# Switching the attention and FFN kernel to its general eight-round path, with register-valued semaphore waits on the Vector engine set apart from the instructions that follow

A Trainium2 kernel in raw Bass, reviewed for correctness before it was run.

## The reference

~~~python
import numpy as np
import jax
import jax.numpy as jnp
def _softmax(x, axis=-1):
    return jax.nn.softmax(x, axis=axis)
def _gelu(x):
    return jax.nn.gelu(x, approximate=True)
def _silu(x):
    return jax.nn.silu(x)
def _sigmoid(x):
    return jax.nn.sigmoid(x)
def _layernorm(x, axis=-1, eps=1e-05):
    m = jnp.mean(x, axis=axis, keepdims=True)
    v = jnp.var(x, axis=axis, keepdims=True)
    return (x - m) / jnp.sqrt(v + eps)
def _scatter_add(tgt, idx, src, axis=0):
    return tgt.at[idx].add(src)
def _segment_sum(src, seg, n):
    return jax.ops.segment_sum(src, seg, n)
kernel_name = 'mk_adaln_ffn_d1_seqx_r4_333706'
def setup_inputs(seed: int=0):
    np.random.seed(seed)
    _w = jnp.asarray
    def _rec_inputs():
        import jax
        import jax.numpy as jnp
        _rk = jax.random.key(seed)
        x = -0.0002928 + 1 * jax.random.normal(jax.random.fold_in(_rk, 1), (8, 512, 256), jnp.float32)
        _lenS = 512 - jax.random.randint(jax.random.fold_in(_rk, 7), (8,), 0, max(1, 512 // 4) + 1, jnp.int32)
        _lenS2 = 512 - jax.random.randint(jax.random.fold_in(_rk, 8), (8,), 0, max(1, 512 // 4) + 1, jnp.int32)
        fside_16xSxS_0 = -5.72187e-05 + 0.999849 * jax.random.normal(jax.random.fold_in(_rk, 11), (16, 512, 512), jnp.float32)
        cond_64 = -0.0265395 + 0.99382 * jax.random.normal(jax.random.fold_in(_rk, 13), (8, 64), jnp.float32)
        _validS = jnp.arange(512)[None, :] < _lenS[:, None]
        _validS2 = jnp.arange(512)[None, :] < _lenS2[:, None]
        _causal = jnp.tril(jnp.ones((512, 512), dtype=bool))
        mask_BxS_bk0 = jnp.logical_not(jnp.broadcast_to(_validS[:, :], (8, 512)))
        return (x, fside_16xSxS_0, cond_64, mask_BxS_bk0)
    x, fside_16xSxS_0, cond_64, mask_BxS_bk0 = _rec_inputs()
    def _L0_cond_setup():
        import jax, jax.numpy as jnp
        import numpy as np
        B, N, DIM, H, DH = (2, 512, 256, 16, 64)
        INNER = H * DH
        EPS = 1e-05
        def layernorm(x, g):
            mean = jnp.mean(x, axis=-1, keepdims=True)
            var = jnp.var(x, axis=-1, keepdims=True)
            return (x - mean) * jax.lax.rsqrt(var + EPS) * g
        key = jax.random.key(seed)
        ks = jax.random.split(key, 10)
        x = jax.random.normal(ks[0], (B, N, DIM), dtype=jnp.float32)
        attn_bias = jax.random.normal(ks[1], (H, N, N), dtype=jnp.float32)
        mask = jax.random.randint(ks[2], (B, N), 0, 2).astype(bool)
        g_in = jnp.ones((DIM,), dtype=jnp.float32)
        null_attn_bias = jax.random.normal(ks[3], (H,), dtype=jnp.float32)
        null_kv = jax.random.normal(ks[4], (2, DH), dtype=jnp.float32)
        Wq = jax.random.normal(ks[5], (DIM, INNER), dtype=jnp.float32) * 0.02
        Wkv = jax.random.normal(ks[6], (DIM, 2 * DH), dtype=jnp.float32) * 0.02
        Wo = jax.random.normal(ks[7], (INNER, DIM), dtype=jnp.float32) * 0.02
        g_out = jnp.ones((DIM,), dtype=jnp.float32)
        return {'x': x, 'attn_bias': attn_bias, 'mask': mask, 'g_in': g_in, 'null_attn_bias': null_attn_bias, 'null_kv': null_kv, 'Wq': Wq, 'Wkv': Wkv, 'Wo': Wo, 'g_out': g_out}
    _L0_cond_all = _L0_cond_setup()
    _L0_cond_in = {k: v for k, v in _L0_cond_all.items() if k in ('g_in', 'null_attn_bias', 'Wq', 'Wkv', 'Wo', 'g_out')}
    del _L0_cond_all
    def _L0_ffn_setup():
        import jax, jax.numpy as jnp
        import numpy as np
        key = jax.random.key(seed)
        ks = jax.random.split(key, 5)
        B, S, D_in, D_out, E, R = (4, 256, 256, 256, 8, 16)
        x = jax.random.normal(ks[0], (B, S, D_in), dtype=jnp.float32)
        weight = jax.random.normal(ks[1], (D_out, D_in), dtype=jnp.float32) / np.sqrt(D_in)
        gate_w = jax.random.normal(ks[2], (E, D_in), dtype=jnp.float32) / np.sqrt(D_in)
        lora_U = jax.random.normal(ks[3], (E, R, D_in), dtype=jnp.float32) / np.sqrt(D_in)
        lora_V = jax.random.normal(ks[4], (E, D_out, R), dtype=jnp.float32) / np.sqrt(R)
        return {'x': x, 'weight': weight, 'gate_w': gate_w, 'lora_U': lora_U, 'lora_V': lora_V}
    _L0_ffn_all = _L0_ffn_setup()
    _L0_ffn_in = {k: v for k, v in _L0_ffn_all.items() if k in ('weight', 'gate_w', 'lora_U', 'lora_V')}
    del _L0_ffn_all
    return {'x': x, 'fside_16xSxS_0': fside_16xSxS_0, 'cond_64': cond_64, 'mask_BxS_bk0': mask_BxS_bk0, 'L0_cond_g_in': _L0_cond_in['g_in'], 'L0_cond_null_attn_bias': _L0_cond_in['null_attn_bias'], 'L0_cond_Wq': _L0_cond_in['Wq'], 'L0_cond_Wkv': _L0_cond_in['Wkv'], 'L0_cond_Wo': _L0_cond_in['Wo'], 'L0_cond_g_out': _L0_cond_in['g_out'], 'L0_ffn_weight': _L0_ffn_in['weight'], 'L0_ffn_gate_w': _L0_ffn_in['gate_w'], 'L0_ffn_lora_U': _L0_ffn_in['lora_U'], 'L0_ffn_lora_V': _L0_ffn_in['lora_V']}
def reference(x, fside_16xSxS_0, cond_64, mask_BxS_bk0, L0_cond_g_in, L0_cond_null_attn_bias, L0_cond_Wq, L0_cond_Wkv, L0_cond_Wo, L0_cond_g_out, L0_ffn_weight, L0_ffn_gate_w, L0_ffn_lora_U, L0_ffn_lora_V):
    import jax
    import jax.numpy as jnp
    def _L0_cond_ref(x, attn_bias, mask, g_in, null_attn_bias, null_kv, Wq, Wkv, Wo, g_out):
        import jax, jax.numpy as jnp
        import numpy as np
        B, N, DIM, H, DH = (2, 512, 256, 16, 64)
        INNER = H * DH
        EPS = 1e-05
        def layernorm(x, g):
            mean = jnp.mean(x, axis=-1, keepdims=True)
            var = jnp.var(x, axis=-1, keepdims=True)
            return (x - mean) * jax.lax.rsqrt(var + EPS) * g
        b, n, _ = x.shape
        scale = DH ** (-0.5)
        xn = layernorm(x, g_in)
        q = (xn @ Wq).reshape(b, n, H, DH).transpose(0, 2, 1, 3) * scale
        kv = xn @ Wkv
        k, v = (kv[..., :DH], kv[..., DH:])
        nk = jnp.broadcast_to(null_kv[0], (b, 1, DH))
        nv = jnp.broadcast_to(null_kv[1], (b, 1, DH))
        k = jnp.concatenate([nk, k], axis=1)
        v = jnp.concatenate([nv, v], axis=1)
        sim = jnp.einsum('bhid,bjd->bhij', q, k)
        null_col = jnp.broadcast_to(null_attn_bias[:, None, None], (H, n, 1))
        bias = jnp.concatenate([null_col, attn_bias], axis=-1)
        sim = sim + bias
        neg = -jnp.finfo(sim.dtype).max
        j = n + 1
        causal_mask = jnp.triu(jnp.ones((n, j), dtype=bool), k=j - n + 1)
        sim = jnp.where(causal_mask, neg, sim)
        mask_p = jnp.pad(mask, ((0, 0), (1, 0)), constant_values=True)
        sim = jnp.where(mask_p[:, None, None, :], sim, neg)
        attn = jax.nn.softmax(sim, axis=-1)
        out = jnp.einsum('bhij,bjd->bhid', attn, v)
        out = out.transpose(0, 2, 1, 3).reshape(b, n, INNER)
        out = out @ Wo
        return layernorm(out, g_out)
    def _L0_ffn_ref(x, weight, gate_w, lora_U, lora_V):
        import jax, jax.numpy as jnp
        import numpy as np
        scaling = 1.0 / lora_U.shape[1]
        B, S, D_in = x.shape
        xt = x.reshape(-1, D_in)
        gate = jax.nn.softmax(xt @ gate_w.T, axis=-1)
        base = xt @ weight.T
        t = jnp.einsum('nh,erh->ner', xt, lora_U)
        lora = jnp.einsum('ne,eor,ner->no', gate, lora_V, t)
        out = base + scaling * lora
        return out.reshape(B, S, -1)
    x = x + _L0_ffn_ref(_L0_cond_ref(x, fside_16xSxS_0, mask_BxS_bk0, L0_cond_g_in, L0_cond_null_attn_bias, cond_64, L0_cond_Wq, L0_cond_Wkv, L0_cond_Wo, L0_cond_g_out), L0_ffn_weight, L0_ffn_gate_w, L0_ffn_lora_U, L0_ffn_lora_V)
    return x
_drawn_inputs = setup_inputs
def setup_inputs(seed=0):
    import zlib
    import numpy as np
    out = dict(_drawn_inputs(seed))
    spreads = {'L0_cond_g_in': (1.0, 0.2), 'L0_cond_g_out': (1.0, 0.2)}
    factors = {}
    for name, (base, spread) in spreads.items():
        noise = np.random.default_rng([zlib.crc32(name.encode()), seed]).standard_normal(out[name].shape)
        drawn = base * np.exp(spread * noise) if base else spread * noise
        out[name] = jnp.asarray(drawn.astype(out[name].dtype))
    for name, factor in factors.items():
        out[name] = (out[name] * factor).astype(out[name].dtype)
    return out
~~~

## The kernel before

This version passed the check below.

~~~python
from contextlib import ExitStack
import concourse.bass as bass
from concourse import mybir
ALU = mybir.AluOpType
ACT = mybir.ActivationFunctionType
AX = mybir.AxisListType
F32 = mybir.dt.float32
BF16 = mybir.dt.bfloat16
U8 = mybir.dt.uint8
I32 = mybir.dt.int32
P = 128
B, N, D = 8, 512, 256
H, DH = 16, 64
INNER = H * DH
DC = D // P
MC = INNER // P
QT = N // P
E, R = 8, 16
EPS = 1e-5
SCALE = DH ** -0.5
FAR = 1e30
FW = D + E * R + E
PART = 4
TAIL = ((0, "out"), (1, "norm"), (2, "ffn"), (2, "gate"), (3, "lora"), (3, "store"))
class Layout:
    def __init__(self, late):
        self.late = late
        self.rounds = 1 if late else B
        self.preps = 2 if late else 1
        self.tiles = PART * self.preps
        self.nk = [P if late else P * (t + 1) for t in range(self.tiles)]
        self.k0 = [P * (t % PART) if late else 0 for t in range(self.tiles)]
        self.units = []
        for t in range(self.tiles):
            per = {P: 4, 2 * P: 2}.get(self.nk[t], 1)
            self.units += [(t, h, per) for h in range(0, H, per)]
        self.nu = len(self.units)
        self.first_side = 1 if late else 0
        self.sides = self.tiles + self.first_side
        last = {}
        for u, (t, h, per) in enumerate(self.units):
            last[t, h // 8] = u + 3
        self.side = {}
        def put(step, piece):
            self.side.setdefault(step, []).append(piece)
        if late:
            for k, name in TAIL:
                put(k, (name, -1, 0))
        for t in range(self.tiles):
            for hf in range(2):
                put(last[t, hf] - 1, ("den", t, hf))
                put(last[t, hf], ("ctx", t, hf))
                put(last[t, hf] + 1, ("turn", t, hf))
            for k, name in TAIL:
                put(last[t, 1] + 2 + k, (name, t, 0))
        self.steps = max(self.side) + 1
        order = ["out", "norm", "ffn", "gate", "lora", "store", "den", "ctx", "turn"]
        for pieces in self.side.values():
            pieces.sort(key=lambda x: (x[1], order.index(x[0]), x[2]))
def attention_ffn(nc, x_d, bias_d, cond_d, mask_d, g_in_d, nb_d, wq_d, wkv_d, wo_d, g_out_d,
                  w_d, gate_d, u_d, v_d, out_d):
    ctx = ExitStack()
    with ctx:
        def sb(name, shape, dt=F32):
            return ctx.enter_context(nc.sbuf_tensor(name, shape, dt))
        def bank(name):
            return ctx.enter_context(nc.psum_tensor(name, [P, 512], F32))
        def sem(name):
            return ctx.enter_context(nc.semaphore(name))
        x_all = sb("x_all", [P, B, QT, D])
        ident = sb("ident", [P, P])
        wq = sb("wq", [P, DC, INNER])
        wkk = sb("wkk", [P, DC, P])
        wvn = sb("wvn", [P, DC, DH + H])
        wo = sb("wo", [P, MC, D])
        wcat = sb("wcat", [P, DC, FW])
        vcat = sb("vcat", [P, D])
        g_in = sb("g_in", [P, DC])
        g_out = sb("g_out", [P, DC])
        null_k = sb("null_k", [P, DH])
        null_v = sb("null_v", [P, DH])
        null_vt = sb("null_vt", [P, 1])
        null_ctx = sb("null_ctx", [P, P])
        null_bias = sb("null_bias", [P, H])
        y_null = sb("y_null", [P, D])
        pick = sb("pick", [P, P], BF16)
        mask_far = sb("mask_far", [P, B, N], BF16)
        xn = sb("xn", [P, PART, D])
        xn_t = sb("xn_t", [P, DC, N])
        q_all = sb("q_all", [P, MC, N])
        kt_all = sb("kt_all", [P, 2, N])
        v_all = sb("v_all", [P, 2, PART, DH])
        ns_all = sb("ns_all", [P, 2, PART, H])
        scores = sb("scores", [P, 3, 512])
        probs = sb("probs", [P, 3, 512])
        probs_t = sb("probs_t", [P, 2, 512])
        attn = sb("attn", [P, 2, 512])
        null_part = sb("null_part", [P, 2, 512])
        attn_t = sb("attn_t", [P, MC, P])
        xt = sb("xt", [P, D])
        xt_t = sb("xt_t", [P, DC, P])
        tg = sb("tg", [P, E * R])
        tg_t = sb("tg_t", [P, P])
        stat = sb("stat", [P, PART, 6])
        mv = sb("mv", [P, PART, 2])
        rstd = sb("rstd", [P, PART])
        half = sb("half", [P, PART])
        neg_max = sb("neg_max", [P, 2, H])
        sums = sb("sums", [P, 2, H])
        small = sb("small", [P, 5, 2, 8])
        ostat = sb("ostat", [P, 6])
        omv = sb("omv", [P, 2])
        orstd = sb("orstd", [P, 1])
        gate_s = sb("gate_s", [P, 4, E])
        big = sb("big", [P, H * P * (1 + 2 + 3 + 4)])
        starts = [0, H * P, 3 * H * P, 6 * H * P]
        bias_all = [big[:, s:s + H * P * (j + 1)].rearrange("p (h k) -> p h k", h=H)
                    for j, s in enumerate(starts)]
        o = [0]
        def carve(n):
            o[0] += n
            return big[:, o[0] - n:o[0]]
        bias_late = carve(H * P).rearrange("p (h k) -> p h k", h=H)
        q_late = carve(MC * N).rearrange("p (m n) -> p m n", m=MC)
        kt_late = carve(2 * N).rearrange("p (e n) -> p e n", e=2)
        w_raw = carve(2 * D).rearrange("p (o d) -> p o d", o=2)
        u_raw = carve(D)
        gate_raw = carve(D)
        v_raw = carve(2 * E * R).rearrange("p (o n) -> p o n", o=2)
        wkv_raw = carve(DC * P).rearrange("p (c n) -> p c n", c=DC)
        wqk = carve(DC * INNER).rearrange("p (c h e) -> p c h e", c=DC, h=H)
        mask_raw = carve(B * N // 4).bitcast(U8).rearrange("p (b n) -> p b n", b=B)
        s_bank = [bank("s_bank0"), bank("s_bank1")]
        t_bank = [bank("t_bank0"), bank("t_bank1")]
        c_bank = [bank("c_bank0"), bank("c_bank1")]
        x_bank = bank("x_bank")
        m_bank = bank("m_bank")
        q_banks = s_bank + t_bank
        NAMES = """x_late_in x_rest_in wq_in wkv_in small_in mask_in bias_in wo_in ffn_in
            ident_zero ident_ready consts_ready wq_scaled wkk_ready wqk_ready null_q_ready bias_neg
            bias_ready mask_ready ffn_ps0 ffn_ps1 wcat_ready vcat_ps vcat_ready null_ctx_ready
            stats_done mv_done var_done rstd_done xn_done xnt_ps xnt_dve xnt_act k_ps kt_done v_ps v_done
            q_ps q_act q_dve s_ps scores_done exp_done t_ps probs_t_done pv_done
            delta_done p0_done den_done rden_done p0n_done null_part_done attn_mul_done attn_done
            attn_t_ps attn_t_done o_ps ostat_done omv_done ovar_done orstd_done xt_done xtt_ps xtt_done
            f_ps gmax_done gexp_done grec_done gate_done tg_done tgt_ps tgt_done y_ps y_done rest_done
            stored""".split()
        s = {n: sem(n) for n in NAMES}
        def at(r, per, n):
            return r * per + n
        def q_of(p):
            return q_late if p else q_all
        def kt_of(p):
            return kt_late if p else kt_all
        block = ctx.enter_context(nc.Block())
        def sp_setup(eng):
            eng.dma_start(x_all[:, :, QT - 1, :],
                          x_d[:, (QT - 1) * P:, :].rearrange("b p d -> p b d")).then_inc(s["x_late_in"], 16)
            eng.dma_start(wkv_raw, wkv_d.rearrange("(c p) n -> p c n", c=DC)).then_inc(s["wkv_in"], 16)
            eng.dma_start(wq[:, :, :], wq_d.rearrange("(c p) n -> p c n", c=DC)).then_inc(s["wq_in"], 16)
            eng.dma_start(bias_late, bias_d[:, (QT - 1) * P:, (QT - 1) * P:]
                          .rearrange("h p k -> p h k")).then_inc(s["bias_in"], 16)
            for b in range(B):
                eng.dma_start(x_all[:, b, 0:QT - 1, :],
                              x_d[b, 0:(QT - 1) * P, :].rearrange("(t p) d -> p t d", p=P)).then_inc(s["x_rest_in"], 16)
        def act_setup_dma(eng):
            with nc.allow_non_contiguous_dma("gains and the null value, one word a partition"):
                eng.dma_start(g_in[:, :], g_in_d.rearrange("(c p) -> p c", c=DC)).then_inc(s["small_in"], 16)
                eng.dma_start(g_out[:, :], g_out_d.rearrange("(c p) -> p c", c=DC)).then_inc(s["small_in"], 16)
                for e in range(2):
                    eng.dma_start(null_vt[e * DH:(e + 1) * DH, :], cond_d[1:2, :].rearrange("a p -> p a")).then_inc(s["small_in"], 16)
            eng.dma_start(null_k[:, :], cond_d[0:1, :].to_broadcast((P, DH))).then_inc(s["small_in"], 16)
            eng.dma_start(null_v[:, :], cond_d[1:2, :].to_broadcast((P, DH))).then_inc(s["small_in"], 16)
            eng.dma_start(null_bias[:, :], nb_d.rearrange("(a h) -> a h", a=1).to_broadcast((P, H))).then_inc(s["small_in"], 16)
            eng.dma_start(mask_raw.rearrange("p b n -> p (b n)"),
                          mask_d.rearrange("(a b) n -> a (b n)", a=1).to_broadcast((P, B * N))).then_inc(s["mask_in"], 16)
            eng.dma_start(w_raw, w_d.rearrange("(o p) d -> p o d", p=P)).then_inc(s["ffn_in"], 16)
            eng.dma_start(u_raw, u_d.rearrange("e r d -> (e r) d")).then_inc(s["ffn_in"], 16)
            eng.dma_start(gate_raw[0:E, :], gate_d).then_inc(s["ffn_in"], 16)
            for c in range(2):
                eng.dma_start(v_raw[:, c, :].rearrange("p (e r) -> p e r", e=E),
                              v_d[:, c * P:(c + 1) * P, :].rearrange("e p r -> p e r")).then_inc(s["ffn_in"], 16)
            eng.dma_start(wo[:, :, :], wo_d.rearrange("(m p) n -> p m n", m=MC)).then_inc(s["wo_in"], 16)
        SMALL = 7 * 16
        def pool_setup(eng):
            g = nc.gpsimd
            g.memset(ident[:, :], 0.0).then_inc(s["ident_zero"], 1)
            eng.wait_ge(s["ident_zero"], 1)
            g.affine_select(out=ident[:, :], in_=ident[:, :], compare_op=ALU.not_equal, fill=1.0, base=0,
                            pattern=[[-1, P]], channel_multiplier=1).then_inc(s["ident_ready"], 1)
            g.memset(pick[:, :], 0.0)
            g.memset(half[:, :], -0.5)
            g.memset(kt_all[:, :, :], 0.0)
            g.memset(kt_late, 0.0).then_inc(s["consts_ready"], 1)
            eng.wait_ge(s["consts_ready"], 1)
            g.memset(pick[0:1, :], 1.0).then_inc(s["consts_ready"], 1)
            eng.wait_ge(s["small_in"], SMALL)
            for c in range(DC):
                eng.wait_ge(s["wq_scaled"], c + 1)
                g.tensor_tensor(wqk[:, c, :, :], wq[:, c, :].rearrange("p (h e) -> p h e", h=H),
                                null_k[:, None, :].to_broadcast((P, H, DH)), ALU.mult).then_inc(s["wqk_ready"], 1)
            eng.wait_ge(s["bias_neg"], 1)
            g.affine_select(out=bias_late, in_=bias_late, compare_op=ALU.is_ge, fill=FAR, base=0,
                            pattern=[[0, H], [-1, P]], channel_multiplier=1).then_inc(s["bias_ready"], 1)
        def pool_general_bias(eng):
            for j in range(QT):
                eng.wait_ge(s["bias_neg"], 2 + j)
                own = bias_all[j][:, :, j * P:(j + 1) * P]
                nc.gpsimd.affine_select(out=own, in_=own, compare_op=ALU.is_ge, fill=FAR, base=0,
                                        pattern=[[0, H], [-1, P]], channel_multiplier=1).then_inc(s["bias_ready"], 1)
        def pool_round(eng, L, r):
            g = nc.gpsimd
            for p in range(L.preps):
                eng.wait_ge(s["var_done"], at(r, L.preps, p + 1))
                g.tensor_tensor(rstd[:, :], mv[:, :, 1], half[:, :], ALU.pow).then_inc(s["rstd_done"], 1)
            for n in range(L.steps):
                for name, t, hf in L.side.get(n, ()):
                    i = 2 * t + hf
                    if name == "den":
                        eng.wait_ge(s["p0n_done"], at(r, 2 * L.tiles, i + 1))
                        g.tensor_tensor(null_part[:, hf, :].rearrange("p (h e) -> p h e", h=8),
                                        small[:, 3, hf, :].unsqueeze(2).to_broadcast((P, 8, DH)),
                                        null_v[:, None, :].to_broadcast((P, 8, DH)), ALU.mult).then_inc(s["null_part_done"], 1)
                    if name == "ctx":
                        eng.wait_ge(s["null_part_done"], at(r, 2 * L.tiles, i + 1))
                        eng.wait_ge(s["attn_mul_done"], at(r, 2 * L.tiles, i + 1))
                        g.tensor_tensor(attn[:, hf, :], attn[:, hf, :], null_part[:, hf, :], ALU.add).then_inc(s["attn_done"], 1)
                    if name == "out":
                        k = t + L.first_side
                        eng.wait_ge(s["ovar_done"], at(r, L.sides, k + 1))
                        g.tensor_tensor(orstd[:, :], omv[:, 1:2], half[:, 0:1], ALU.pow).then_inc(s["orstd_done"], 1)
                    if name == "store" and t < 0:
                        eng.wait_ge(s["y_done"], 1)
                        eng.wait_ge(s["x_rest_in"], 16 * B)
                        for b in range(B):
                            part = x_all[:, b, 0:QT - 1, :]
                            g.tensor_tensor(part, part, y_null[:, None, :].to_broadcast((P, QT - 1, D)),
                                            ALU.add).then_inc(s["rest_done"], 1)
        def dve_setup(eng):
            v = nc.vector
            eng.wait_ge(s["small_in"], SMALL)
            eng.wait_ge(s["wkv_in"], 16)
            for c in range(DC):
                v.tensor_scalar(wkk[:, c, 0:DH], wkv_raw[:, c, 0:DH], g_in[:, c:c + 1], None, ALU.mult)
                v.tensor_scalar(wkk[:, c, DH:P], wkv_raw[:, c, 0:DH], g_in[:, c:c + 1], None, ALU.mult)
                last = v.tensor_scalar(wvn[:, c, 0:DH], wkv_raw[:, c, DH:P], g_in[:, c:c + 1], None, ALU.mult)
            last.then_inc(s["wkk_ready"], 1)
            eng.wait_ge(s["wq_in"], 16)
            for c in range(DC):
                v.tensor_scalar(wq[:, c, :], wq[:, c, :], g_in[:, c:c + 1], -SCALE, ALU.mult, ALU.mult).then_inc(s["wq_scaled"], 1)
            v.tensor_copy(null_ctx[:, :], null_vt[:, 0:1].to_broadcast((P, P))).then_inc(s["null_ctx_ready"], 1)
            eng.wait_ge(s["bias_in"], 16)
            v.tensor_scalar(bias_late, bias_late, -1.0, None, ALU.mult).then_inc(s["bias_neg"], 1)
            eng.wait_ge(s["mask_in"], 16)
            v.tensor_scalar(mask_far[:, :, (QT - 1) * P:], mask_raw[:, :, (QT - 1) * P:], -FAR, FAR, ALU.mult, ALU.add).then_inc(s["mask_ready"], 1)
            for c in range(DC):
                eng.wait_ge(s["wqk_ready"], c + 1)
                v.tensor_reduce(wvn[:, c, DH:DH + H], wqk[:, c, :, :], axis=AX.X, op=ALU.add).then_inc(s["null_q_ready"], 1)
            for c, bk in enumerate((x_bank, m_bank)):
                eng.wait_ge(s[f"ffn_ps{c}"], 1)
                v.tensor_scalar(wcat[:, c, :], bk[:, 0:FW], g_out[:, c:c + 1], None, ALU.mult).then_inc(s["wcat_ready"], 1)
            eng.wait_ge(s["vcat_ps"], 1)
            v.tensor_scalar(vcat[:, :], x_bank[:, 0:D], 1.0 / R, None, ALU.mult).then_inc(s["vcat_ready"], 1)
        def dve_general_setup(eng):
            v = nc.vector
            v.tensor_scalar(mask_far[:, :, 0:(QT - 1) * P], mask_raw[:, :, 0:(QT - 1) * P], -FAR, FAR, ALU.mult, ALU.add).then_inc(s["mask_ready"], 1)
            for j in range(QT):
                eng.wait_ge(s["bias_in"], 16 * (2 + j))
                v.tensor_scalar(bias_all[j], bias_all[j], -1.0, None, ALU.mult).then_inc(s["bias_neg"], 1)
        def dve_round(eng, L, r):
            v = nc.vector
            for p in range(L.preps):
                for j in range(PART):
                    t = PART * p + j
                    xin = x_all[:, t, QT - 1, :] if L.late else x_all[:, r, j, :]
                    if p:
                        eng.wait_ge(s["xn_done"], at(r, L.tiles, PART * p))
                    v.bn_stats(stat[:, j, :], xin).then_inc(s["stats_done"], 1)
                for j in range(PART):
                    eng.wait_ge(s["stats_done"], at(r, L.tiles, PART * p + j + 1))
                    v.bn_aggr(mv[:, j, :], stat[:, j, :]).then_inc(s["mv_done"], 1)
                eng.wait_ge(s["mv_done"], at(r, L.tiles, PART * p + PART))
                v.tensor_scalar(mv[:, :, 1], mv[:, :, 1], EPS, None, ALU.add).then_inc(s["var_done"], 1)
                eng.wait_ge(s["rstd_done"], at(r, L.preps, p + 1))
                if p:
                    eng.wait_ge(s["xnt_ps"], at(r, 2 * L.preps, 2 * p))
                for j in range(PART):
                    t = PART * p + j
                    xin = x_all[:, t, QT - 1, :] if L.late else x_all[:, r, j, :]
                    v.tensor_scalar(xn[:, j, :], xin, mv[:, j, 0:1], rstd[:, j:j + 1], ALU.subtract, ALU.mult).then_inc(s["xn_done"], 1)
                eng.wait_ge(s["xnt_ps"], at(r, 2 * L.preps, 2 * p + 1))
                v.tensor_copy(xn_t[:, 0, :], t_bank[0][:, :]).then_inc(s["xnt_dve"], 1)
                eng.wait_ge(s["v_ps"], at(r, L.preps, p + 1))
                both = c_bank[1][:, 0:PART * (DH + H)].rearrange("p (j n) -> p j n", j=PART)
                v.tensor_copy(v_all[:, p, :, :], both[:, :, 0:DH])
                v.tensor_tensor(ns_all[:, p, :, :], both[:, :, DH:], null_bias[:, None, :].to_broadcast((P, PART, H)),
                                ALU.subtract).then_inc(s["v_done"], 1)
                for m in range(1, MC, 2):
                    eng.wait_ge(s["q_ps"], at(r, MC * L.preps, MC * p + m + 1))
                    v.tensor_copy(q_of(p)[:, m, :], q_banks[m % 4][:, :]).then_inc(s["q_dve"], 1)
            def scores_of(u):
                t, h0, per = L.units[u]
                nk = L.nk[t]
                eng.wait_ge(s["s_ps"], at(r, L.nu, u + 1))
                if u >= 3:
                    eng.wait_ge(s["exp_done"], at(r, L.nu, u - 2))
                if u == 0:
                    eng.wait_ge(s["v_done"], at(r, L.preps, L.preps))
                    eng.wait_ge(s["bias_ready"], 1 if L.late else 1 + QT)
                for i in range(per):
                    h = h0 + i
                    bias = bias_late[:, h, :] if L.late else bias_all[t][:, h, :]
                    last = v.tensor_tensor_reduce(
                        out=scores[:, u % 3, i * nk:(i + 1) * nk], in0=s_bank[u % 2][:, i * nk:(i + 1) * nk], in1=bias,
                        scale=1.0, scalar=ns_all[:, t // PART, t % PART, h:h + 1], op0=ALU.add, op1=ALU.min,
                        accum_out=neg_max[:, t % 2, h:h + 1])
                last.then_inc(s["scores_done"], 1)
            def probs_t_of(u):
                t, _, per = L.units[u]
                w = per * L.nk[t]
                eng.wait_ge(s["t_ps"], at(r, L.nu, u + 1))
                if u >= 2:
                    eng.wait_ge(s["pv_done"], at(r, L.nu, u - 1))
                v.tensor_copy(probs_t[:, u % 2, 0:w], t_bank[u % 2][:, 0:w]).then_inc(s["probs_t_done"], 1)
            last_unit = {(t, h // 8): u for u, (t, h, _) in enumerate(L.units)}
            for n in range(L.steps):
                if n < L.nu:
                    scores_of(n)
                if 2 <= n < L.nu + 2:
                    probs_t_of(n - 2)
                for name, t, hf in L.side.get(n, ()):
                    i, k = 2 * t + hf, t + L.first_side
                    hs = slice(8 * hf, 8 * hf + 8)
                    if name == "den":
                        eng.wait_ge(s["scores_done"], at(r, L.nu, last_unit[t, hf] + 1))
                        v.tensor_tensor(small[:, 0, hf, :], neg_max[:, t % 2, hs], ns_all[:, t // PART, t % PART, hs],
                                        ALU.subtract).then_inc(s["delta_done"], 1)
                        eng.wait_ge(s["p0_done"], at(r, 2 * L.tiles, i + 1))
                        eng.wait_ge(s["exp_done"], at(r, L.nu, last_unit[t, hf] + 1))
                        v.tensor_tensor(small[:, 2, hf, :], small[:, 1, hf, :], sums[:, t % 2, hs], ALU.add).then_inc(s["den_done"], 1)
                        eng.wait_ge(s["den_done"], at(r, 2 * L.tiles, i + 1))
                        v.reciprocal(small[:, 4, hf, :], small[:, 2, hf, :]).then_inc(s["rden_done"], 1)
                        eng.wait_ge(s["rden_done"], at(r, 2 * L.tiles, i + 1))
                        v.tensor_tensor(small[:, 3, hf, :], small[:, 1, hf, :], small[:, 4, hf, :], ALU.mult).then_inc(s["p0n_done"], 1)
                    if name == "ctx":
                        eng.wait_ge(s["pv_done"], at(r, L.nu, last_unit[t, hf] + 1))
                        if t:
                            eng.wait_ge(s["attn_t_ps"], at(r, 2 * L.tiles, i - 1))
                        v.tensor_tensor(attn[:, hf, :].rearrange("p (h e) -> p h e", h=8),
                                        c_bank[hf][:, :].rearrange("p (h e) -> p h e", h=8),
                                        small[:, 4, hf, :].unsqueeze(2).to_broadcast((P, 8, DH)), ALU.mult).then_inc(s["attn_mul_done"], 1)
                    if name == "out":
                        eng.wait_ge(s["o_ps"], at(r, L.sides, k + 1))
                        v.bn_stats(ostat[:, :], m_bank[:, 0:D]).then_inc(s["ostat_done"], 1)
                        eng.wait_ge(s["ostat_done"], at(r, L.sides, k + 1))
                        v.bn_aggr(omv[:, :], ostat[:, :]).then_inc(s["omv_done"], 1)
                        eng.wait_ge(s["omv_done"], at(r, L.sides, k + 1))
                        v.tensor_scalar(omv[:, 1:2], omv[:, 1:2], EPS, None, ALU.add).then_inc(s["ovar_done"], 1)
                    if name == "norm":
                        eng.wait_ge(s["orstd_done"], at(r, L.sides, k + 1))
                        v.tensor_scalar(xt[:, :], m_bank[:, 0:D], omv[:, 0:1], orstd[:, 0:1],
                                        ALU.subtract, ALU.mult).then_inc(s["xt_done"], 1)
                    if name == "gate":
                        eng.wait_ge(s["f_ps"], at(r, L.sides, k + 1))
                        v.tensor_reduce(gate_s[:, 0, 0:1], m_bank[:, D + E * R:FW], axis=AX.X, op=ALU.max,
                                        negate=True).then_inc(s["gmax_done"], 1)
                        eng.wait_ge(s["gexp_done"], at(r, L.sides, k + 1))
                        v.reciprocal(gate_s[:, 0, 2:3], gate_s[:, 0, 1:2]).then_inc(s["grec_done"], 1)
                        eng.wait_ge(s["grec_done"], at(r, L.sides, k + 1))
                        v.tensor_scalar(gate_s[:, 2, :], gate_s[:, 1, :], gate_s[:, 0, 2:3], None, ALU.mult).then_inc(s["gate_done"], 1)
                        eng.wait_ge(s["gate_done"], at(r, L.sides, k + 1))
                        v.tensor_tensor(tg[:, :].rearrange("p (e q) -> p e q", e=E),
                                        m_bank[:, D:D + E * R].rearrange("p (e q) -> p e q", e=E),
                                        gate_s[:, 2, :].unsqueeze(2).to_broadcast((P, E, R)), ALU.mult).then_inc(s["tg_done"], 1)
                    if name == "store":
                        eng.wait_ge(s["y_ps"], at(r, L.sides, k + 1))
                        if t < 0:
                            v.tensor_copy(y_null[:, :], m_bank[:, 0:D]).then_inc(s["y_done"], 1)
                        else:
                            row = x_all[:, t, QT - 1, :] if L.late else x_all[:, r, t, :]
                            v.tensor_tensor(row, m_bank[:, 0:D], row, ALU.add).then_inc(s["y_done"], 1)
        def act_round(eng, L, r):
            a = nc.scalar
            for p in range(L.preps):
                eng.wait_ge(s["xnt_ps"], at(r, 2 * L.preps, 2 * p + 2))
                a.activation(xn_t[:, 1, :], t_bank[1][:, :], ACT.Copy).then_inc(s["xnt_act"], 1)
                eng.wait_ge(s["k_ps"], at(r, L.preps, p + 1))
                a.activation(kt_of(p)[0:DH, 0, :], c_bank[0][0:DH, :], ACT.Copy)
                a.activation(kt_of(p)[DH:P, 1, :], c_bank[0][DH:P, :], ACT.Copy).then_inc(s["kt_done"], 1)
                for m in range(0, MC, 2):
                    eng.wait_ge(s["q_ps"], at(r, MC * L.preps, MC * p + m + 1))
                    a.activation(q_of(p)[:, m, :], q_banks[m % 4][:, :], ACT.Copy).then_inc(s["q_act"], 1)
            for n in range(L.steps):
                if n < L.nu:
                    t, h0, per = L.units[n]
                    nk = L.nk[t]
                    eng.wait_ge(s["scores_done"], at(r, L.nu, n + 1))
                    if n >= 3:
                        eng.wait_ge(s["t_ps"], at(r, L.nu, n - 2))
                    for i in range(per):
                        h = h0 + i
                        last = a.activation(probs[:, n % 3, i * nk:(i + 1) * nk], scores[:, n % 3, i * nk:(i + 1) * nk],
                                            ACT.Exp, bias=neg_max[:, t % 2, h:h + 1], scale=-1.0,
                                            accum_out=sums[:, t % 2, h:h + 1])
                    last.then_inc(s["exp_done"], 1)
                for name, t, hf in L.side.get(n, ()):
                    i, k = 2 * t + hf, t + L.first_side
                    if name == "den":
                        eng.wait_ge(s["delta_done"], at(r, 2 * L.tiles, i + 1))
                        a.activation(small[:, 1, hf, :], small[:, 0, hf, :], ACT.Exp).then_inc(s["p0_done"], 1)
                    if name == "turn":
                        eng.wait_ge(s["attn_t_ps"], at(r, 2 * L.tiles, i + 1))
                        a.activation(attn_t[:, 4 * hf:4 * hf + 4, :], x_bank[:, :].rearrange("p (m q) -> p m q", m=4),
                                     ACT.Copy).then_inc(s["attn_t_done"], 1)
                    if name == "norm":
                        eng.wait_ge(s["xtt_ps"], at(r, L.sides, k + 1))
                        a.activation(xt_t[:, :, :], x_bank[:, 0:D].rearrange("p (c q) -> p c q", c=DC), ACT.Copy).then_inc(s["xtt_done"], 1)
                    if name == "gate":
                        eng.wait_ge(s["gmax_done"], at(r, L.sides, k + 1))
                        a.activation(gate_s[:, 1, :], m_bank[:, D + E * R:FW], ACT.Exp, bias=gate_s[:, 0, 0:1],
                                     accum_out=gate_s[:, 0, 1:2]).then_inc(s["gexp_done"], 1)
                    if name == "lora":
                        eng.wait_ge(s["tgt_ps"], at(r, L.sides, k + 1))
                        a.activation(tg_t[:, :], x_bank[:, 0:P], ACT.Copy).then_inc(s["tgt_done"], 1)
        def pe_setup(eng):
            pe = nc.tensor
            eng.wait_ge(s["ident_ready"], 1)
            eng.wait_ge(s["ffn_in"], 16 * 5)
            for c, bk in enumerate((x_bank, m_bank)):
                cols = slice(c * P, (c + 1) * P)
                for o2 in range(2):
                    pe.transpose(bk[:, o2 * P:(o2 + 1) * P], w_raw[:, o2, cols], ident[:, :])
                pe.transpose(bk[:, D:D + P], u_raw[:, cols], ident[:, :])
                pe.transpose(bk[:, D + P:FW], gate_raw[0:E, cols], ident[0:E, 0:E]).then_inc(s[f"ffn_ps{c}"], 1)
            eng.wait_ge(s["wcat_ready"], 1)
            pe.transpose(x_bank[:, 0:P], v_raw[:, 0, :], ident[:, :])
            pe.transpose(x_bank[:, P:D], v_raw[:, 1, :], ident[:, :]).then_inc(s["vcat_ps"], 1)
        def pe_round(eng, L, r, first):
            pe = nc.tensor
            for p in range(L.preps):
                for c in range(DC):
                    if c == 0 and p:
                        eng.wait_ge(s["q_act"], at(r, 4 * L.preps, 4 * p))
                        eng.wait_ge(s["q_dve"], at(r, 4 * L.preps, 4 * p))
                    for j in range(PART):
                        if c == 0:
                            eng.wait_ge(s["xn_done"], at(r, L.tiles, PART * p + j + 1))
                        last = pe.transpose(t_bank[c][:, j * P:(j + 1) * P], xn[:, j, c * P:(c + 1) * P], ident[:, :])
                    last.then_inc(s["xnt_ps"], 1)
                eng.wait_ge(s["xnt_dve"], at(r, L.preps, p + 1))
                eng.wait_ge(s["xnt_act"], at(r, L.preps, p + 1))
                if first and p == 0:
                    eng.wait_ge(s["wkk_ready"], 1)
                for c in range(DC):
                    last = pe.matmul(c_bank[0][:, :], wkk[:, c, :], xn_t[:, c, :], start=(c == 0), stop=(c == DC - 1))
                last.then_inc(s["k_ps"], 1)
                if first and p == 0:
                    eng.wait_ge(s["null_q_ready"], DC)
                if p:
                    eng.wait_ge(s["v_done"], at(r, L.preps, p))
                for j in range(PART):
                    for c in range(DC):
                        last = pe.matmul(c_bank[1][:, j * (DH + H):(j + 1) * (DH + H)], xn_t[:, c, j * P:(j + 1) * P],
                                         wvn[:, c, :], start=(c == 0), stop=(c == DC - 1))
                last.then_inc(s["v_ps"], 1)
                for m in range(MC):
                    if m >= 4:
                        eng.wait_ge(s["q_dve" if m % 2 else "q_act"], at(r, 4 * L.preps, 4 * p + m // 2 - 1))
                    for c in range(DC):
                        last = pe.matmul(q_banks[m % 4][:, :], wq[:, c, m * P:(m + 1) * P], xn_t[:, c, :],
                                         start=(c == 0), stop=(c == DC - 1))
                    last.then_inc(s["q_ps"], 1)
            eng.wait_ge(s["q_act"], at(r, 4 * L.preps, 4 * L.preps))
            eng.wait_ge(s["q_dve"], at(r, 4 * L.preps, 4 * L.preps))
            eng.wait_ge(s["kt_done"], at(r, L.preps, L.preps))
            eng.wait_ge(s["v_done"], at(r, L.preps, L.preps))
            if first:
                eng.wait_ge(s["mask_ready"], 1 if L.late else 2)
                eng.wait_ge(s["consts_ready"], 2)
                eng.wait_ge(s["null_ctx_ready"], 1)
                eng.wait_ge(s["vcat_ready"], 1)
                eng.wait_ge(s["wcat_ready"], 2)
                eng.wait_ge(s["wo_in"], 16)
            last_unit = {(t, h // 8): u for u, (t, h, _) in enumerate(L.units)}
            for n in range(L.steps):
                if n < L.nu:
                    t, h0, per = L.units[n]
                    nk, k0, p, j = L.nk[t], L.k0[t], t // PART, t % PART
                    bk = s_bank[n % 2]
                    if n >= 2:
                        eng.wait_ge(s["scores_done"], at(r, L.nu, n - 1))
                    if L.late:
                        far = mask_far[:, t, (QT - 1) * P:]
                    else:
                        far = mask_far[:, r, 0:nk]
                    pe.matmul(bk[:, 0:per * nk], pick[:, :], far.unsqueeze(1).to_broadcast((P, per, nk)), start=True, stop=False)
                    if per == 1:
                        last = pe.matmul(bk[:, 0:nk], q_of(p)[:, h0 // 2, j * P:(j + 1) * P],
                                         kt_of(p)[:, h0 % 2, k0:k0 + nk], start=False, stop=True)
                    else:
                        for i in range(0, per, 2):
                            last = pe.matmul(bk[:, i * nk:(i + 2) * nk].rearrange("p (e k) -> p e k", e=2),
                                             q_of(p)[:, (h0 + i) // 2, j * P:(j + 1) * P],
                                             kt_of(p)[:, :, k0:k0 + nk], start=False, stop=(i == per - 2))
                    last.then_inc(s["s_ps"], 1)
                if 2 <= n < L.nu + 2:
                    u = n - 2
                    t, h0, per = L.units[u]
                    eng.wait_ge(s["exp_done"], at(r, L.nu, u + 1))
                    if u >= 2:
                        eng.wait_ge(s["probs_t_done"], at(r, L.nu, u - 1))
                    for i in range(per * L.nk[t] // P):
                        last = pe.transpose(t_bank[u % 2][:, i * P:(i + 1) * P], probs[:, u % 3, i * P:(i + 1) * P], ident[:, :])
                    last.then_inc(s["t_ps"], 1)
                if 3 <= n < L.nu + 3:
                    u = n - 3
                    t, h0, per = L.units[u]
                    nb = L.nk[t] // P
                    eng.wait_ge(s["probs_t_done"], at(r, L.nu, u + 1))
                    if h0 % 8 == 0 and t:
                        eng.wait_ge(s["attn_mul_done"], at(r, 2 * L.tiles, 2 * (t - 1) + h0 // 8 + 1))
                    for i in range(per):
                        h = h0 + i
                        for kb in range(nb):
                            last = pe.matmul(c_bank[h // 8][:, (h % 8) * DH:(h % 8 + 1) * DH],
                                             probs_t[:, u % 2, (i * nb + kb) * P:(i * nb + kb + 1) * P],
                                             v_all[:, t // PART, L.k0[t] // P + kb, :], start=(kb == 0), stop=(kb == nb - 1))
                    last.then_inc(s["pv_done"], 1)
                for name, t, hf in L.side.get(n, ()):
                    i, k = 2 * t + hf, t + L.first_side
                    if name == "turn":
                        eng.wait_ge(s["attn_done"], at(r, 2 * L.tiles, i + 1))
                        if i:
                            eng.wait_ge(s["attn_t_done"], at(r, 2 * L.tiles, i))
                        if k:
                            eng.wait_ge(s["xtt_done"], at(r, L.sides, x_reads(L, n, t, hf)[0]))
                            eng.wait_ge(s["tgt_done"], at(r, L.sides, x_reads(L, n, t, hf)[1]))
                        for m in range(4):
                            last = pe.transpose(x_bank[:, m * P:(m + 1) * P], attn[:, hf, m * P:(m + 1) * P], ident[:, :])
                        last.then_inc(s["attn_t_ps"], 1)
                    if name == "out":
                        if t >= 0:
                            eng.wait_ge(s["attn_t_done"], at(r, 2 * L.tiles, 2 * t + 2))
                        if k:
                            eng.wait_ge(s["y_done"], at(r, L.sides, k))
                        for m in range(MC):
                            last = pe.matmul(m_bank[:, 0:D], null_ctx[:, :] if t < 0 else attn_t[:, m, :], wo[:, m, :],
                                             start=(m == 0), stop=(m == MC - 1))
                        last.then_inc(s["o_ps"], 1)
                    if name == "norm":
                        eng.wait_ge(s["xt_done"], at(r, L.sides, k + 1))
                        free_x(eng, L, r, n, name, t, hf)
                        for c in range(DC):
                            last = pe.transpose(x_bank[:, c * P:(c + 1) * P], xt[:, c * P:(c + 1) * P], ident[:, :])
                        last.then_inc(s["xtt_ps"], 1)
                    if name == "ffn":
                        eng.wait_ge(s["xtt_done"], at(r, L.sides, k + 1))
                        for c in range(DC):
                            last = pe.matmul(m_bank[:, 0:FW], xt_t[:, c, :], wcat[:, c, :], start=(c == 0), stop=(c == DC - 1))
                        last.then_inc(s["f_ps"], 1)
                    if name == "lora":
                        eng.wait_ge(s["tg_done"], at(r, L.sides, k + 1))
                        free_x(eng, L, r, n, name, t, hf)
                        pe.transpose(x_bank[:, 0:P], tg[:, :], ident[:, :]).then_inc(s["tgt_ps"], 1)
                        eng.wait_ge(s["tgt_done"], at(r, L.sides, k + 1))
                        pe.matmul(m_bank[:, 0:D], tg_t[:, :], vcat[:, :], start=False, stop=True,
                                  skip_group_check=True).then_inc(s["y_ps"], 1)
        def uses_of_x(L, n, piece):
            seen = {"turn": 0, "norm": 0, "lora": 0}
            for m in range(n + 1):
                for q in L.side.get(m, ()):
                    if m == n and q == piece:
                        return seen
                    if q[0] in seen:
                        seen[q[0]] += 1
            return seen
        def free_x(eng, L, r, n, name, t, hf):
            seen = uses_of_x(L, n, (name, t, hf))
            if seen["turn"]:
                eng.wait_ge(s["attn_t_done"], at(r, 2 * L.tiles, seen["turn"]))
            if seen["norm"]:
                eng.wait_ge(s["xtt_done"], at(r, L.sides, seen["norm"]))
            if seen["lora"]:
                eng.wait_ge(s["tgt_done"], at(r, L.sides, seen["lora"]))
        def x_reads(L, n, t, hf):
            seen = uses_of_x(L, n, ("turn", t, hf))
            return seen["norm"], seen["lora"]
        LATE, ALL = Layout(True), Layout(False)
        USE = "late"
        def sp_general_bias(eng):
            eng.wait_ge(s["bias_ready"], 1)
            eng.wait_ge(s["vcat_ready"], 1)
            eng.wait_ge(s["null_q_ready"], DC)
            eng.wait_ge(s["mask_ready"], 2)
            eng.wait_ge(s["consts_ready"], 2)
            for j in range(QT):
                eng.dma_start(bias_all[j], bias_d[:, j * P:(j + 1) * P, 0:(j + 1) * P]
                              .rearrange("h p k -> p h k")).then_inc(s["bias_in"], 16)
        def sp_round(eng, L, r):
            for t in range(-L.first_side, L.tiles):
                if t < 0:
                    continue
                eng.wait_ge(s["y_done"], at(r, L.sides, t + L.first_side + 1))
                if L.late:
                    eng.dma_start(out_d[t, (QT - 1) * P:, :], x_all[:, t, QT - 1, :]).then_inc(s["stored"], 16)
                else:
                    eng.dma_start(out_d[r, t * P:(t + 1) * P, :] if isinstance(r, int) else
                                  out_d[bass.ds(r, 1), t * P:(t + 1) * P, :].rearrange("a p d -> (a p) d"),
                                  x_all[:, r, t, :]).then_inc(s["stored"], 16)
        def all_rounds(eng, body):
            if USE == "late":
                body(LATE, 0, True)
            else:
                body(ALL, 0, True)
                with eng.Fori(1, B) as r:
                    body(ALL, r, False)
        @block.sync
        def _(sp):
            sp_setup(sp)
            if USE == "all":
                sp_general_bias(sp)
            all_rounds(sp, lambda L, r, first: sp_round(sp, L, r))
            sp.wait_ge(s["stored"], 16 * (2 * B if USE == "late" else B * QT))
        @block.gpsimd
        def _(pool):
            pool_setup(pool)
            if USE == "all":
                pool_general_bias(pool)
            all_rounds(pool, lambda L, r, first: pool_round(pool, L, r))
        @block.scalar
        def _(act):
            act_setup_dma(act)
            if USE == "all":
                pass
            all_rounds(act, lambda L, r, first: act_round(act, L, r))
            if USE == "late":
                for b in range(B):
                    act.wait_ge(s["rest_done"], b + 1)
                    act.dma_start(out_d[b, 0:(QT - 1) * P, :].rearrange("(t p) d -> p t d", p=P),
                                  x_all[:, b, 0:QT - 1, :]).then_inc(s["stored"], 16)
        @block.vector
        def _(dve):
            dve_setup(dve)
            dve.wait_ge(s["x_late_in"], 16)
            if USE == "all":
                dve.wait_ge(s["x_rest_in"], 16 * B)
                dve_general_setup(dve)
            all_rounds(dve, lambda L, r, first: dve_round(dve, L, r))
        @block.tensor
        def _(pe):
            pe_setup(pe)
            all_rounds(pe, lambda L, r, first: pe_round(pe, L, r, first))
_INS = ["x", "fside_16xSxS_0", "cond_64", "mask_BxS_bk0", "L0_cond_g_in", "L0_cond_null_attn_bias", "L0_cond_Wq",
        "L0_cond_Wkv", "L0_cond_Wo", "L0_cond_g_out", "L0_ffn_weight", "L0_ffn_gate_w", "L0_ffn_lora_U",
        "L0_ffn_lora_V"]
def kernel(**inputs):
    import numpy as np
    import concourse.bacc as bacc
    from concourse import mybir as mb
    from concourse.bass_utils import run_bass_kernel_spmd
    nc = bacc.Bacc("TRN2", target_bir_lowering=False, num_devices=1)
    arrays, args = {}, []
    for name in _INS:
        a = np.ascontiguousarray(inputs[name])
        arrays[f"in_{name}"] = a
        args.append(nc.dram_tensor(f"in_{name}", a.shape, mb.dt.from_np(a.dtype), kind="ExternalInput").ap())
    args.append(nc.dram_tensor("out", (B, N, D), mb.dt.float32, kind="ExternalOutput").ap())
    attention_ffn(nc, *args)
    r = run_bass_kernel_spmd(nc, [arrays], core_ids=[0])
    return r.results[0]["out"]
~~~

## The change

The kernel now runs its general path. Every query tile of every batch attends over all its causal keys, with batch 0 traced statically and batches 1 to 7 in a `Fori` loop on each engine. The four negated, causally filled bias blocks are loaded into `big` over the setup scratch and stay there for all rounds. Inside the loop `held` puts a `sem_inc` on `wait_taken` between a register-valued wait and `bn_aggr` or `tensor_tensor_reduce`, so that those instructions carry no such wait themselves.

~~~diff
--- before.py
+++ after.py
@@ -143,12 +143,15 @@
             q_ps q_act q_dve s_ps scores_done exp_done t_ps probs_t_done pv_done
             delta_done p0_done den_done rden_done p0n_done null_part_done attn_mul_done attn_done
             attn_t_ps attn_t_done o_ps ostat_done omv_done ovar_done orstd_done xt_done xtt_ps xtt_done
             f_ps gmax_done gexp_done grec_done gate_done tg_done tgt_ps tgt_done y_ps y_done rest_done
-            stored""".split()
+            stored wait_taken""".split()
         s = {n: sem(n) for n in NAMES}
         def at(r, per, n):
             return r * per + n
+        def held(eng, r):
+            if not isinstance(r, int):
+                eng.sem_inc(s["wait_taken"], 1)
         def q_of(p):
             return q_late if p else q_all
         def kt_of(p):
             return kt_late if p else kt_all
@@ -277,8 +280,9 @@
                         eng.wait_ge(s["xn_done"], at(r, L.tiles, PART * p))
                     v.bn_stats(stat[:, j, :], xin).then_inc(s["stats_done"], 1)
                 for j in range(PART):
                     eng.wait_ge(s["stats_done"], at(r, L.tiles, PART * p + j + 1))
+                    held(eng, r)
                     v.bn_aggr(mv[:, j, :], stat[:, j, :]).then_inc(s["mv_done"], 1)
                 eng.wait_ge(s["mv_done"], at(r, L.tiles, PART * p + PART))
                 v.tensor_scalar(mv[:, :, 1], mv[:, :, 1], EPS, None, ALU.add).then_inc(s["var_done"], 1)
                 eng.wait_ge(s["rstd_done"], at(r, L.preps, p + 1))
@@ -306,8 +310,9 @@
                     eng.wait_ge(s["exp_done"], at(r, L.nu, u - 2))
                 if u == 0:
                     eng.wait_ge(s["v_done"], at(r, L.preps, L.preps))
                     eng.wait_ge(s["bias_ready"], 1 if L.late else 1 + QT)
+                held(eng, r)
                 for i in range(per):
                     h = h0 + i
                     bias = bias_late[:, h, :] if L.late else bias_all[t][:, h, :]
                     last = v.tensor_tensor_reduce(
@@ -352,8 +357,9 @@
                     if name == "out":
                         eng.wait_ge(s["o_ps"], at(r, L.sides, k + 1))
                         v.bn_stats(ostat[:, :], m_bank[:, 0:D]).then_inc(s["ostat_done"], 1)
                         eng.wait_ge(s["ostat_done"], at(r, L.sides, k + 1))
+                        held(eng, r)
                         v.bn_aggr(omv[:, :], ostat[:, :]).then_inc(s["omv_done"], 1)
                         eng.wait_ge(s["omv_done"], at(r, L.sides, k + 1))
                         v.tensor_scalar(omv[:, 1:2], omv[:, 1:2], EPS, None, ALU.add).then_inc(s["ovar_done"], 1)
                     if name == "norm":
@@ -585,9 +591,9 @@
         def x_reads(L, n, t, hf):
             seen = uses_of_x(L, n, ("turn", t, hf))
             return seen["norm"], seen["lora"]
         LATE, ALL = Layout(True), Layout(False)
-        USE = "late"
+        USE = "all"
         def sp_general_bias(eng):
             eng.wait_ge(s["bias_ready"], 1)
             eng.wait_ge(s["vcat_ready"], 1)
             eng.wait_ge(s["null_q_ready"], DC)
~~~

## The check

The check is the build for the chip, then a run in the instruction-level simulator with its race detector on. The run must end, and the outputs must be finite and agree with the reference within bounds. The ways it can end:

A. it passes
B. a data race: two accesses to the same memory (SBUF, PSUM or DRAM) that nothing orders, a PSUM bank conflict among them
C. a semaphore race: a wait that different increments can meet, or an increment or clear that is not ordered with a wait and can change what the wait sees
D. deadlock or hang: instructions wait on each other for ever, whether the build finds the cycle, the simulator stops, or the run times out
E. NaN or inf turns up in an output or on the way
F. wrong values: finite, but they differ from the reference by more than the check allows
G. a read of memory that was never written or still holds another tile's data, or an access out of bounds
H. the build refuses the kernel: no space, an operand or instruction that the hardware rules do not allow, or a check of the builder such as low-precision accumulation
I. the chip stops the program with an error

## The review, before the run

The switch to `USE = "all"` makes a path live that the passing version never built: `sp_general_bias`, `dve_general_setup`, `pool_general_bias`, `Layout(False)` and the `Fori` rounds.

**Schedule.** The tiles have `nk` 128, 256, 384 and 512, with 4, 8, 16 and 16 units, so `nu` is 44, `sides` is 4 and `steps` is 52. Tile 0 has `out` at step 8, `norm` at 9, `ffn` and `gate` at 10, `lora` and `store` at 11. `turn(1,0)` sorts after `lora(0)` in step 11. Each wait followed through these steps points to an earlier step, or to earlier work in the same step, so no cycle appears.

**Reuse across rounds.**
- `t_bank`, `s_bank`, `c_bank` and `m_bank`: PE starts a round behind `xn_done`. DVE issues that after its last reads of the previous round. Safe.
- `xn_t`, `kt_all`, `q_all`, `v_all`: each is rewritten only after a signal that PE gives after the previous round's matmuls. Safe.
- `scores`, `probs_t`: the last `den` and `ctx` wait for all 44 `exp_done` and `pv_done`. Safe.
- `probs`: ACT waits for the new round's `xnt_ps`, which PE signals after its old transposes. Safe.
- `x_bank`: `turn(0,0)` has no reader wait, but `lora(3)` already waited for `tgt_done` in the previous round. Safe.
- `small`, `null_part`, `attn`: `out(t)` waits for `o_ps` before the next tile's `den`. Safe.

**Overlay in `big`.** The general biases cover `bias_late`, `kt_late`, the raw weights, `wqk` and `mask_raw`. SP waits for `bias_ready` 1, `vcat_ready` 1, `null_q_ready` 2, `mask_ready` 2 and `consts_ready` 2, which covers every reader and the memset. Safe.

**Shapes and numbers.** With `per == 1` the head picks `h0 % 2` of `kt_all` and `h0 // 2` of `q_all`, which is right. PV groups run one after another in a bank, so a later `start` clears only bits that are no longer needed. The largest masked score is about 2e30, which is finite and goes to zero in `Exp`.

**`held`.** Only DVE increments `wait_taken` and nothing waits on it: 52 increments a round, 364 in all. No order depends on it. Whether other instructions in the loop accept a register wait, for example `bn_stats` after `o_ps`, is a build question that the code does not settle.

**Least trusted place: `bias_in`.** The first increment is clean: DVE waits for 16 before SP can go on. SP then starts four loads with no wait between them, each ending `.then_inc(s["bias_in"], 16)`. DVE consumes them singly with `eng.wait_ge(s["bias_in"], 16 * (2 + j))`, at 32, 48, 64 and 80.

At the wait for 32 the count stands at 16 and up to four loads are outstanding. The 16 still missing may come from block 0, or from any of blocks 1 to 3, or from a mix of their engine completions. Nothing ties 32 to `bias_all[0]`, which `v.tensor_scalar(bias_all[j], ...)` then negates in place.

The Trainium skill's page "DMA: Bandwidth & Descriptors" says that completion is not FIFO per issuing engine. It asks for one semaphore per in-flight transfer because a later DMA's increments can fill an earlier wait. Only the wait for 80 is sound.

Every other shared DMA semaphore here is waited for in full: `small_in` at 112, `ffn_in` at 80, `x_rest_in` at 128, `stored` at 512. The cure is one semaphore per block, or a single wait for 80 before the loop over `j`.

If the detector took loads from one queue as ordered, this would pass, since the rest holds up.

Chances: A 26%, B 8%, C 47%, D 3%, E 1%, F 3%, G 1%, H 10%, I 1%.

Forecast: C

## The result

The version failed with a semaphore race.

~~~text
SemaphoreRace: DVE (I-937) waits for semaphore $106 bias_in >= 32, which can be met by SP (I-69) (incremented it to 32) and also by SP (I-72) (incremented it to 80): on hardware the wait may pass after either.
~~~

## The repair

A later version passed the same check. Against the failing version:

~~~diff
--- before.py
+++ after.py
@@ -136,7 +136,7 @@
         x_bank = bank("x_bank")
         m_bank = bank("m_bank")
         q_banks = s_bank + t_bank
-        NAMES = """x_late_in x_rest_in wq_in wkv_in small_in mask_in bias_in wo_in ffn_in
+        NAMES = """x_late_in x_rest_in wq_in wkv_in small_in mask_in bias_in bias_in0 bias_in1 bias_in2 bias_in3 wo_in ffn_in
             ident_zero ident_ready consts_ready wq_scaled wkk_ready wqk_ready null_q_ready bias_neg
             bias_ready mask_ready ffn_ps0 ffn_ps1 wcat_ready vcat_ps vcat_ready null_ctx_ready
             stats_done mv_done var_done rstd_done xn_done xnt_ps xnt_dve xnt_act k_ps kt_done v_ps v_done
@@ -268,7 +268,7 @@
             v = nc.vector
             v.tensor_scalar(mask_far[:, :, 0:(QT - 1) * P], mask_raw[:, :, 0:(QT - 1) * P], -FAR, FAR, ALU.mult, ALU.add).then_inc(s["mask_ready"], 1)
             for j in range(QT):
-                eng.wait_ge(s["bias_in"], 16 * (2 + j))
+                eng.wait_ge(s[f"bias_in{j}"], 16)
                 v.tensor_scalar(bias_all[j], bias_all[j], -1.0, None, ALU.mult).then_inc(s["bias_neg"], 1)
         def dve_round(eng, L, r):
             v = nc.vector
@@ -601,7 +601,7 @@
             eng.wait_ge(s["consts_ready"], 2)
             for j in range(QT):
                 eng.dma_start(bias_all[j], bias_d[:, j * P:(j + 1) * P, 0:(j + 1) * P]
-                              .rearrange("h p k -> p h k")).then_inc(s["bias_in"], 16)
+                              .rearrange("h p k -> p h k")).then_inc(s[f"bias_in{j}"], 16)
         def sp_round(eng, L, r):
             for t in range(-L.first_side, L.tiles):
                 if t < 0:
~~~

## Which parts matter

Each of these was run through the same check:

- only the part of the repair at lines 139 to 139 (from `NAMES = """x_late_in x_rest_in wq_in wkv_in small_in mask_in bias_in w`) of the failing version: failed with a semaphore race, as before
- the repair without its part at lines 271 to 271 (from `eng.wait_ge(s["bias_in"], 16 * (2 + j))`) of the failing version: deadlocked ("DeadlockException: Deadlock detected! / simulate(): machine quiescent with 45 timeline(s) still parked — deadlock: /   core 0 I-172: parked on SemWait { wait: SyncWait { sync_type: semaphore, id: 120, ant_name: Some("bias_neg"), wait_mode: sem_ge_imm, wait_value: Some(2), wait_reg: None }, receive_overhead_ns: 8 }")
- the repair without its part at lines 604 to 604 (from `.rearrange("h p k -> p h k")).then_inc(s["bias_in"], 16)`) of the failing version: deadlocked ("DeadlockException: Deadlock detected! / simulate(): machine quiescent with 45 timeline(s) still parked — deadlock: /   core 0 I-172: parked on SemWait { wait: SyncWait { sync_type: semaphore, id: 120, ant_name: Some("bias_neg"), wait_mode: sem_ge_imm, wait_value: Some(2), wait_reg: None }, receive_overhead_ns: 8 }")

## Why

**The fault.** `sp_general_bias` starts four loads back to back. Each load ends with `.then_inc(s["bias_in"], 16)`, and no wait separates one load from the next. `dve_general_setup` consumes them one at a time with `eng.wait_ge(s["bias_in"], 16 * (2 + j))`, at 32, 48, 64 and 80. The first three waits assume that the loads finish in the order of `j`.

**The count.** One earlier load, `bias_late` in `sp_setup`, takes `bias_in` to 16. DVE waits for that 16 in `dve_setup` before it negates `bias_late`. Pool filters `bias_late` afterwards and raises `bias_ready`, and SP waits for `bias_ready` before the four loads. The count is therefore exactly 16 when they start.

From there any 16 engine completions, mixed from several of the loads, can bring it to 32. The tool names two candidates for the wait at 32. I-69 "incremented it to 32", which by count is the load of block 0. I-72 "incremented it to 80", which by count is the fifth load on this semaphore, block 3.

Nothing orders I-72 after DVE's wait, so the wait may pass with block 3's increments in the count. `v.tensor_scalar(bias_all[j], bias_all[j], -1.0, ...)` could then negate block 0 before all of it has landed. The waits at 48 and 64 have the same weakness, though the tool printed only the first. The wait at 80 needs all five loads and is sound.

**Where it came from.** Both functions already stood in the passing version, but `USE = "late"` left them out of the build. In that build `bias_in` carried one load and one wait for 16. The switch to `"all"` brought the four loads in.

**The repair.** It has three parts:
- four new names in `NAMES`;
- the wait `eng.wait_ge(s[f"bias_in{j}"], 16)`;
- the increment `.then_inc(s[f"bias_in{j}"], 16)`.

Each block now has its own semaphore, and 16 can be reached only by that block's load. This cures the fault. It does not merely quiet the checker, because the negation of block `j` now waits for the full completion of block `j`.

**What the partial runs show.**
- The names alone still race as before, since no wait or increment uses them.
- Without the new wait, DVE waits for `bias_in` to reach 32, but only the `bias_late` load still raises it, to 16.
- Without the new increment, DVE waits for `bias_in0` to reach 16, and no instruction raises it.

In both deadlocks DVE's wait comes before the `tensor_scalar` that raises `bias_neg`. `bias_neg` therefore stays at 1, from `dve_setup`. Pool's first wait in `pool_general_bias` asks for 2, which is the parked wait that the message prints. Pool waits for DVE, and DVE waits for an increment that never comes; it is starvation and not a cycle. DVE's own wait is not in the printed excerpt and is read from the code.

The wait and the increment must therefore change together. The names are needed for the lookup `s[f"bias_in{j}"]`; the repair without them was not run.

**What has no part in it.** The repaired version keeps `wait_taken`, `held` and `USE = "all"`, and it passes. A single wait for 80 before the loop over `j` should also work, at the price of overlap; not run.

## On a chip

Yes, it could do harm: DVE could negate a bias block before all of it has landed, which could leave part of that block with the wrong sign or with stale contents and give wrong scores with no error. This rests on the Trainium skill's page "DMA: Bandwidth & Descriptors", which says that a later transfer's engine completions can fill an earlier wait on a shared semaphore and reports stale data from this on trn2. No chip run of this kernel is shown.

## The review in hindsight

The review named the letter and the line. The deciding step was to fix the count at the wait: "At the wait for 32 the count stands at 16 and up to four loads are outstanding." It then asked which loads could supply the missing 16, and block 3 was among its answers, as in the tool's message. Its first suggested cure, one semaphore per block, is the repair that passed.

It also separated `bias_in` from the other shared DMA semaphores by checking that each of those is waited for at its full total.

Two doubts stayed open, and the runs settle them. It kept 26% for a pass in case the detector took loads from one queue as ordered, while the page it cited denies that order on the chip and says nothing of the detector; the tool's message shows that the detector does not assume it. It also kept 10% for a build refusal over register-valued waits. The repaired version still has those waits, `bn_stats` after `o_ps` included, and it passes the check.

## What to carry to other kernels

When a switch makes a dormant path live, recount every semaphore that the path shares with setup code. For each wait on a DMA semaphore, ask which transfers may be in flight at that moment; a wait below the total of those started with no wait between them is not tied to any one of them, even if one engine issued them all in order. Give each separately consumed transfer its own semaphore, or wait for the full total, and change the increment and its wait together, since changing only one of them here ended in a deadlock.
